# A change to a kernel

A Trainium2 kernel in raw Bass. Each change is traced through the code before it is run; then its result is given, and at the end why.

## The inputs

From the reference program:

~~~python
kernel_name = 'mk_gnn_ffn_d1_gnn_r8_116ae7'
~~~

The reference program's inputs, by name, type and shape:

~~~text
x: float32 [6250, 256]
src: int32 [100000]
dst: int32 [100000]
edge_attr_3: float32 [100000, 3]
L0_gnn_W: float32 [256, 256]
L0_gnn_a_src: float32 [8, 32]
L0_gnn_a_dst: float32 [8, 32]
L0_gnn_edge_W: float32 [256, 3]
L0_gnn_edge_b: float32 [256]
L0_gnn_bias: float32 [256]
L0_ffn_Wr: float32 [256, 8]
L0_ffn_br: float32 [8]
L0_ffn_ln_g: float32 [8, 256]
L0_ffn_ln_b: float32 [8, 256]
L0_ffn_W1: float32 [8, 256, 1024]
L0_ffn_b1: float32 [8, 1024]
L0_ffn_W2: float32 [8, 1024, 256]
L0_ffn_b2: float32 [8, 256]
~~~

## The kernel

This version passes the check below. Parts that the changes do not touch are left out, as marked.

~~~python
from contextlib import ExitStack
import concourse.bass as bass
from concourse import mybir
F32 = mybir.dt.float32
I32 = mybir.dt.int32
ALU = mybir.AluOpType
ACT = mybir.ActivationFunctionType
AX = mybir.AxisListType
ds = bass.ds
P = 128
N, IN, H, D, EF, E = 6250, 256, 8, 32, 3, 100000
X, HID, TOPK = 8, 1024, 2
HD = H * D
KH = IN // P
HW = H * (D + 1)
HS = HD + H
J = -(-N // P)
# ... lines 18 to 20 left out
U = 2
UE = U * P
CS = 8
CT = CS * U
SLOTS = -(-(-(-E // UE) + J - 1) // CS) * CS
PAIRS = SLOTS - J + 1
T = PAIRS * U
NCH = SLOTS // CS
EP = T * P
R = 8
SG = -(-SLOTS // P)
TS = SLOTS * U
HALVES = 2 * NCH
RING, RENC, HJ, OH, OT = 18, 5, 4, 4, 3
LAG = 2 * CS
# ... lines 36 to 43 left out
assert GROUPS * GT == J and SLOTS % CS == 0 and RING % 2 == 0
# ... lines 45 to 50 left out
ACC_WORDS = J * HS
# ... lines 52 to 65 left out
def merge_stats(nc, dve, st, mv, turn, merged, var_made):
# ... lines 67 to 70 left out
    nc.vector.tensor_tensor(mv[:, 1, :], mv[:, 1, :], mv[:, 1, :], ALU.mult).then_inc(merged, 1)
    nc.vector.tensor_scalar(mv[:, 4, :], mv[:, 0, :], 0.5, None, ALU.mult)
    dve.wait_ge(merged, turn * 4 + 4)
    nc.vector.scalar_tensor_tensor(mv[:, 3, :], mv[:, 1, :], IN / 4.0, mv[:, 2, :], ALU.mult, ALU.add).then_inc(var_made, 1)
def prepare(nc, c, d):
    with ExitStack() as ctx:
# ... lines 77 to 86 left out
        class Region:
            def __init__(self, start, end):
                self.at, self.end = start, end
            def take(self, n, rows=slice(0, P)):
# ... lines 91 to 93 left out
        work, lists = Region(H_AT + J * HS, ACC_AT), Region(ACC_AT, REST_AT)
        row = slice(0, 1)
# ... lines 96 to 99 left out
        rhs_h = work.take(KH * HS).rearrange("p (k n) -> p k n", k=KH)
        zeros = work.take(UE)
# ... lines 102 to 112 left out
        dst_rows, src_rows, rel, src_f, ea_rows = (lists.take(SG * n).rearrange("p (g e) -> p g e", g=SG) for n in (UE, UE, UE, UE, (EF + 1) * UE))
        link = lists.take(SG * UE)
# ... lines 115 to 118 left out
        pairs = dict(k=U)
        dst_pairs, src_pairs, ea_pairs = (table.rearrange("(s k) e -> s (k e)", **pairs) for table in (d.dst_rows, d.src_rows, d.ea_rows))
        ps = c.psum
# ... lines 122 to 125 left out
        bank = lambda k: 2 if k == GT - 1 else k % 2
        block = ctx.enter_context(nc.Block())
        @block.gpsimd
        def _(pool):
            ia = dict(allow_small_or_imprecise_dtypes=True)
            pool.iota(c.iota_row[:, :], [[1, P]], base=0, channel_multiplier=0, **ia).then_inc(consts_made, 1)
            pool.iota(c.iota_p[:, :], [[0, 1]], base=0, channel_multiplier=1, **ia).then_inc(consts_made, 1)
# ... lines 133 to 146 left out
        def _(sp):
            with nc.allow_non_contiguous_dma(reason="last target of each edge pair"):
                sp.dma_start(hi_row.bitcast(I32), dst_pairs.rearrange("s e -> e s")[UE - 1:UE, :]).then_inc(hi_loaded, 16)
# ... lines 150 to 162 left out
            def tables(n):
                i, k0, k1 = cuts[n]
                sp.wait_ge(h_copied, i * GT + k1 + 2)
                sp.dma_start(d.h_tab[(i * GT + k0) * P:(i * GT + k1) * P, :].rearrange("(k p) n -> p k n", p=P),
                             h_all[:, (i * GT + k0) * HS:(i * GT + k1) * HS].rearrange("p (k n) -> p k n", k=k1 - k0)).then_inc(rows_stored, 16)
            def attributes(g):
                of = ea_rows[:, g, :].rearrange("p (k f e) -> p k f e", k=U, f=EF + 1)
                to = d.ea_slots[:, g * P:(g + 1) * P, :].rearrange("f p (k e) -> p k f e", k=U)
                for k in range(U):
# ... lines 172 to 185 left out
            with nc.allow_non_contiguous_dma(reason="last target of the slot before"):
                sp.dma_start(prev, d.rel[0:SG * P, UE - 1:UE].rearrange("(g p) e -> p (g e)", p=P)).then_inc(prev_loaded, 16)
            tables(4)
            sp.wait_ge(links_made, 3)
            sp.dma_start(d.link.rearrange("(g p k) e -> p g (k e)", p=P, k=U), link.rearrange("p (g e) -> p g e", g=SG)).then_inc(c.links_stored, 16)
# ... lines 191 to 195 left out
        def _(act):
# ... lines 197 to 199 left out
            for k in range(KH):
                act.dma_start(rhs_h[:, k, 0:HD], d.WT[k * P:(k + 1) * P, :]).then_inc(w_loaded, 16)
            for r in range(4):
                heads = d.ew.rearrange("f (h d) -> f h d", d=D + 1)[:, r % 2 * 4:r % 2 * 4 + 4, 0:D]
                act.dma_start(c.ew[32 * r:32 * r + EF + 1, :].rearrange("f (h d) -> f h d", d=D), heads).then_inc(small_loaded, 16)
# ... lines 205 to 212 left out
            def take_xT(i, k):
                act.wait_ge(xT_made, i * GT + (k + 1))
                act.wait_ge(h_made, i * GT + (k + 1))
                nc.scalar.copy(xT[:, bank(k), :], ps[:, XT + bank(k), 0:IN]).then_inc(xT_copied, 1)
            def take_h(i, k):
                act.wait_ge(h_made, i * GT + (k + 3))
                nc.scalar.copy(h_all[:, ds((i * GT + k) * HS, HS)], ps[:, HB + bank(k), 0:HS]).then_inc(h_copied, 1)
            def turn_back(q):
                act.wait_ge(turned, q + 1)
                to = c.nrel[:, q * 4 * P:(q + 1) * 4 * P].rearrange("p (g s k) -> p g k s", s=P, k=U)
                of = ps[:, VAL + q, 0:4 * P].rearrange("p (g k s) -> p g k s", s=P, k=U)
# ... lines 224 to 240 left out
        def _(pe):
# ... lines 242 to 254 left out
            def turn(i, k):
                pe.wait_ge(xn_made, i * GT + (k + 1))
                pe.wait_ge(xT_copied, i * GT + (k + 1))
                for m in range(KH):
                    last = nc.tensor.transpose(ps[:, XT + bank(k), m * P:(m + 1) * P], xn[:, k, m * P:(m + 1) * P], c.ident[:, :])
                last.then_inc(xT_made, 1)
            def project(i, k):
                pe.wait_ge(xT_copied, i * GT + (k + 3))
                pe.wait_ge(h_copied, i * GT + (k + 1))
                for m in range(KH):
                    last = nc.tensor.matmul(ps[:, HB + bank(k), 0:HS], xT[:, bank(k), m * P:(m + 1) * P], rhs_h[:, m, :],
                                            start=(m == 0), stop=(m == KH - 1))
                last.then_inc(h_made, 1)
            def turn_list(n, rows, made):
                pe.wait_ge(made, 1)
                for q in range(2):
                    if n:
                        pe.wait_ge(turned_back, q + 1)
                    for m in range(4):
                        last = nc.tensor.transpose(ps[:, VAL + q, m * P:(m + 1) * P], rows[:, 2 * q + m // U, m % U * P:(m % U + 1) * P], c.ident[:, :])
# ... lines 275 to 289 left out
        def _(dve):
# ... lines 291 to 293 left out
            nc.vector.tensor_scalar(c.ident[:, :], c.iota_row[:, :], c.iota_p[:, :], None, ALU.is_equal).then_inc(c.consts_ready, 1)
            nc.vector.tensor_scalar(c.tri[:, :], c.iota_row[:, :], c.iota_p[:, :], None, ALU.is_gt).then_inc(c.consts_ready, 1)
            nc.vector.tensor_scalar(p_by32.bitcast(I32), p_int.bitcast(I32), 5, None, ALU.logical_shift_right).then_inc(derived, 1)
            nc.vector.tensor_scalar(p_by8.bitcast(I32), p_int.bitcast(I32), 3, None, ALU.logical_shift_right).then_inc(derived, 1)
            nc.vector.tensor_scalar(c.low_t[:, :], low_row[0:H, :], c.iota_p[0:H, :], None, ALU.is_equal)
# ... lines 299 to 302 left out
            nc.vector.scalar_tensor_tensor(p_low, p_by8_f, -float(H), c.iota_p[:, :], ALU.mult, ALU.add).then_inc(derived, 1)
            nc.vector.tensor_scalar(c.block_ones[:, :], bo_row, p_by32_f, None, ALU.is_equal)
            nc.vector.tensor_scalar(c.tile_mask[:, :], c.iota_row[:, 0:CT], p_by8_f, None, ALU.is_equal)
            dve.wait_ge(derived, 5)
            nc.vector.tensor_scalar(c.low[:, :], c.iota_row[:, 0:H], p_low, None, ALU.is_equal)
# ... lines 308 to 322 left out
            def normalise(i, k):
                if i:
                    dve.wait_ge(xT_made, (i - 1) * GT + (k + 1))
                nc.vector.tensor_scalar(xn[:, k, :], x_all[:, (i * GT + k) * IN:(i * GT + k + 1) * IN], mv[:, 4, k:k + 1],
                                        rs[:, k:k + 1], ALU.subtract, ALU.mult).then_inc(xn_made, 1)
            tiles = rel.rearrange("p g (k e) -> p (g k) e", k=U)
            links = link.rearrange("p (t e) -> p t e", e=P)
            def targets_and_sources():
                dve.wait_ge(tiles_gathered, 16 * 3 * SG)
                dve.wait_ge(j_made, 2)
                nc.vector.tensor_tensor(rel, dst_rows.bitcast(I32), j_col.unsqueeze(2).to_broadcast([P, SG, UE]), ALU.subtract).then_inc(rel_made, 1)
                nc.vector.tensor_copy(src_f, src_rows.bitcast(I32)).then_inc(src_made, 1)
            def same_node():
                dve.wait_ge(rel_made, 1)
                nc.vector.tensor_tensor(links[:, :, 1:P], tiles[:, :, 1:P], tiles[:, :, 0:P - 1], ALU.is_equal).then_inc(links_made, 1)
                nc.vector.memset(links[:, :, 0:1], -BIG).then_inc(links_made, 1)
                for q in range(1, 4):
                    nc.vector.tensor_tensor(ends[:, :, q], rel[:, :, (0, 0, P - 1, P)[q]], rel[:, :, (0, P - 1, P, UE - 1)[q]], ALU.is_equal).then_inc(ends_same, 1)
                dve.wait_ge(links_made, 2)
                nc.vector.tensor_scalar(links[:, :, 1:P], links[:, :, 1:P], -0.5, 2 * BIG, ALU.add, ALU.mult).then_inc(links_made, 1)
            def turn_back(q):
                dve.wait_ge(turned, 2 + q + 1)
                to = c.src[:, q * 4 * P:(q + 1) * 4 * P].rearrange("p (g s k) -> p g k s", s=P, k=U)
                of = ps[:, VAL + q, 0:4 * P].rearrange("p (g k s) -> p g k s", s=P, k=U)
# ... lines 347 to 356 left out
            nc.vector.tensor_copy(rhs_h[:, :, HD:HS], ps[:, WA, 0:KH * H].rearrange("p (k h) -> p k h", k=KH)).then_inc(wa_copied, 1)
# ... lines 358 to 375 left out
            nc.vector.tensor_scalar(j_col_i.bitcast(I32), j_col, float(HS), None, ALU.mult).then_inc(t_made, 1)
            nc.vector.tensor_scalar(j_col, j_col, float(P), None, ALU.mult).then_inc(j_made, 1)
# ... lines 378 to 393 left out
def load_words(nc, row, engine):
    _, values = nc.values_load_multi_w_load_instructions(
        row, engines=(engine,), min_val=0, max_val=(J - 1) * HS,
        skip_runtime_bounds_check_because="t(s) is capped at PAIRS - 1, and s - t(s) lies from 0 to J - 1 as targets lie below N")
    return values
def edges(nc, c, d):
    with ExitStack() as ctx:
        (hd_done, enc_done, red_done, agg_done, back_done, turned, chained, spread, factored, flipped) = semaphores(
            nc, ctx, "g_hd", "g_enc", "g_red", "g_agg", "g_back", "g_turned", "g_chained", "g_spread", "g_factored", "g_flipped")
        (hj_made, relu_done, square_made, oh_made, red_taken, leaky_made, factor_made, exp_made, ex_made, first_kept) = semaphores(
            nc, ctx, "g_hj", "g_relu", "g_square", "g_oh", "g_redtaken", "g_leaky", "g_factor", "g_exp", "g_ex", "g_first")
        (oht_made, prod_made, msg_made, acc_made, alpha_made, scanned, ends_made, chain_scanned, fall_made,
         joined, shifted, diag_made, scale_made, rescaled, cleared, ends_listed) = semaphores(
            nc, ctx, "g_oht", "g_prod", "g_msg", "g_acc", "g_alpha", "g_scanned", "g_ends", "g_cscanned", "g_fall",
            "g_joined", "g_shifted", "g_diag", "g_scale", "g_rescaled", "g_cleared", "g_endl")
        gathered = semaphores(nc, ctx, *[f"g_gat{k}" for k in range(GATS)])
        rel_loaded = semaphores(nc, ctx, *[f"g_rel{b}" for b in range(OT)])
        ea_loaded = semaphores(nc, ctx, "g_ea0", "g_ea1")
        link_loaded = semaphores(nc, ctx, "g_link0", "g_link1")
        h_all = c.h_all
        acc = c.acc
        at, end = H_AT + J * HS, ACC_AT
        def take(n, rows=slice(0, P)):
            nonlocal at
            at += n
            assert at <= end
            return c.arena[rows, at - n:at]
        renc = take(RENC * 2 * 512).rearrange("p (b x e) -> p b x e", b=RENC, x=2)
        oht = take(OT * 4 * UE).rearrange("p (b e) -> p b e", b=OT)
        ea = take(2 * 512).rearrange("p (b e) -> p b e", b=2)
        hj = take(HJ * HD).rearrange("p (b n) -> p b n", b=HJ)
        assert at >= XB_AT + XB * GT * IN
        rows = take(RING * U * HS).rearrange("p (r k n) -> p r k n", r=RING, k=U)
        at, end = REST_AT, ARENA
        oh = take(OH * UE).rearrange("p (b k n) -> p b k n", b=OH, k=U)
        red = take(512)
        alpha, leaky, fwd, top, ex = (take(P) for _ in range(5))
        link = take(2 * (P + 1)).rearrange("p (b e) -> p b e", b=2)
        by_tile, picks = take(2 * CT), take(2 * CT)
        scale = take(H)
        first = take(2)
        heads = slice(0, H)
        chain_link = take(2 * (2 * CT + 1), heads).rearrange("p (b e) -> p b e", b=2)
        c_fwd = take(2 * 2 * CT, heads).rearrange("p (b e) -> p b e", b=2)
        c_top = take(2 * CT, heads)
# ... lines 439 to 444 stand in the diff
        block = ctx.enter_context(nc.Block())
        def parts(ch):
            cut = min(CS, RING - ch * CS % RING)
            return [(0, cut)] + ([(cut, CS)] if cut < CS else [])
        def ring(ch, u0, u1):
            r0 = (ch * CS + u0) % RING
            return rows[:, r0:r0 + u1 - u0, :, :].rearrange("p r k n -> p (r k) n")
        @block.gpsimd
        def _(pool):
            pool.wait_ge(c.rows_stored, 16 * (GROUPS + 1))
            for s in range(SLOTS):
                half = s // 4
                if s % 4 == 0 and half >= 2:
                    pool.wait_ge(gathered[(half - 2) % GATS], ((half - 2) // GATS + 1) * 4 * U * 16)
                if s >= RING:
                    pool.wait_ge(agg_done, s - RING + 1)
                for k in range(U):
                    pool.indirect_dma_start(rows[:, s % RING, k, :], None, d.h_tab[:, :],
                                            bass.IndirectOffsetOnAxis(ap=c.src[:, s * U + k:s * U + k + 1], axis=0)).then_inc(gathered[half % GATS], 16)
        @block.sync
        def _(sp):
            def targets(half):
                if half >= OT:
                    sp.wait_ge(hd_done, 4 * (half - OT + 1))
                    sp.wait_ge(first_kept, (half - OT) // 2 + 1)
                sp.dma_start(oht[:, half % OT, :].rearrange("p (s e) -> p s e", e=UE), d.rel[1 + half * 4:1 + half * 4 + 4, :].partition_broadcast(P)
                             ).then_inc(rel_loaded[half % OT], 16)
            def attributes(half):
                if half >= 2:
                    sp.wait_ge(enc_done, half - 1)
                for r in range(4):
                    y = half * 4 + r // 2 * 2
                    sp.dma_start(ea[32 * r:32 * r + EF + 1, half % 2, :].rearrange("p (s e) -> p s e", e=UE), d.ea_slots[:, y:y + 2, :]
                                 ).then_inc(ea_loaded[half % 2], 16)
            def links(ch):
                if ch >= 2:
                    sp.wait_ge(shifted, ch - 1)
                sp.dma_start(link[:, ch % 2, 0:P], d.link[ch * CT:(ch + 1) * CT, :].unsqueeze(1).to_broadcast([CT, H, P])).then_inc(link_loaded[ch % 2], 16)
                sp.dma_start(chain_link[:, ch % 2, 0:2 * CT], d.ends[ch * 2 * CT:(ch + 1) * 2 * CT].partition_broadcast(H)).then_inc(link_loaded[ch % 2], 16)
            sp.wait_ge(c.lists_stored, 16 * U * SG)
            attributes(0)
# ... lines 486 to 494 left out
            for half in range(2, HALVES):
                attributes(half)
                if half + 1 < HALVES:
                    targets(half + 1)
                if half % 2 and half // 2 + 1 < NCH:
                    links(half // 2 + 1)
            sp.wait_ge(hd_done, SLOTS)
            sp.wait_ge(alpha_made, 2 * NCH)
            for b in range(XB):
                sp.dma_start(c.x2[b], d.x[b * GT * P:(b + 1) * GT * P, :].rearrange("(k p) i -> p k i", p=P)).then_inc(c.x_loaded[b], 16)
            w1 = c.arena[:, W1_AT:W1_AT + W1_WORDS].rearrange("p (k e n) -> p k e n", k=KH, e=X)
            for e in range(X):
                sp.dma_start(w1[:, :, e, :], d.W1[e].rearrange("(k p) n -> p k n", p=P)).then_inc(c.w1_loaded, 16)
        @block.scalar
        def _(act):
            def node_rows(s, js):
                if s >= HJ:
                    act.wait_ge(hd_done, (s - HJ) // 2 * 2 + 2)
                nc.scalar.copy(hj[:, s % HJ, :], h_all[:, ds(js[s % CS], HD)]).then_inc(hj_made, 1)
            def relu(g):
                half, y = divmod(g, 2)
                act.wait_ge(enc_done, half + 1)
                if g >= RENC:
                    act.wait_ge(red_done, (g - RENC) // 4 + 1)
                nc.scalar.activation(renc[:, g % RENC, :, :], ps[:, ENC + 2 * y:ENC + 2 * y + 2, :], ACT.Relu).then_inc(relu_done, 1)
            def one_hot(a):
                if a >= OH:
                    act.wait_ge(agg_done, a - OH + 1)
                for k in range(U):
                    nc.scalar.activation(oh[:, a % OH, k, :], c.iota_row[:, :], ACT.Square, bias=c.nrel[:, a * U + k:a * U + k + 1]).then_inc(square_made, 1)
                act.wait_ge(square_made, U * (a + 1))
                nc.scalar.activation(oh[:, a % OH, :, :], oh[:, a % OH, :, :], ACT.Relu, bias=c.ones[:, 0:1], scale=-1.0).then_inc(oh_made, 1)
            def first_edge(ch):
                act.wait_ge(oht_made, 2 * ch + 1)
                nc.scalar.copy(first[:, ch % 2:ch % 2 + 1], oht[:, 2 * ch % OT, 0:1]).then_inc(first_kept, 1)
            def sums(ch):
                act.wait_ge(red_done, ch + 1)
                nc.scalar.copy(red, ps[:, SM, :]).then_inc(red_taken, 1)
            def by_head(ch):
                act.wait_ge(turned, ch + 1)
                nc.scalar.copy(leaky, ps[:, SM, 0:P]).then_inc(leaky_made, 1)
            def factor(ch):
                act.wait_ge(fall_made, ch + 1)
                nc.scalar.activation(fall, fall, ACT.Exp).then_inc(factor_made, 1)
            def exponent(ch):
                act.wait_ge(shifted, ch + 1)
                nc.scalar.activation(ex, ex, ACT.Exp).then_inc(exp_made, 1)
# ... lines 542 to 548 stand in the diff
            node_rows(1, js)
            for i in range(NCH + 2):
                for k in range(CS):
                    s, a, ch = CS * i + k, CS * i + k - LAG, i - 1
                    if 0 <= ch < NCH:
                        if k == 1:
                            sums(ch)
                        if k == 3:
                            by_head(ch)
                        if k == 5:
                            factor(ch)
                        if k == 6:
                            exponent(ch)
                        if k == 7:
                            weights(ch)
                    if i < NCH:
                        if k in (0, 2, 4, 6):
                            relu(4 * i + k // 2)
                        if k == 1:
                            first_edge(i)
                    if s + 2 < SLOTS:
                        if (s + 2) % CS == 0:
                            js = load_words(nc, c.slot_j[0:1, s + 2:s + 2 + CS], mybir.EngineType.Activation)
                        node_rows(s + 2, js)
                    if 0 <= a + 2 < SLOTS:
                        one_hot(a + 2)
        @block.tensor
        def _(pe):
            def encode(half):
                pe.wait_ge(ea_loaded[half % 2], (half // 2 + 1) * 4 * 16)
                pe.wait_ge(relu_done, 2 * half) if half else None
                for r in range(4):
                    rows_r = slice(32 * r, 32 * r + EF + 1)
                    last = nc.tensor.matmul(ps[:, ENC + r, :], c.ew[rows_r, :], ea[rows_r, half % 2, :], start=True, stop=True)
                last.then_inc(enc_done, 1)
            def expand(s):
                half, u = divmod(s // 2 * 2, 4)
                x = s % 2
                if u == 0 and x == 0:
                    pe.wait_ge(oht_made, half + 1)
                if x == 0:
                    pe.wait_ge(hj_made, s + 2)
                if s >= 2:
                    pe.wait_ge(prod_made, s - 1)
                for y in range(2):
                    last = nc.tensor.matmul(ps[:, HDT + x, y * UE:(y + 1) * UE], hj[:, (s // 2 * 2 + y) % HJ, x * P:(x + 1) * P],
                                            oht[:, half % OT, (u + y) * UE:(u + y + 1) * UE], start=True, stop=True)
                last.then_inc(hd_done, 1)
            def reduce(ch):
                pe.wait_ge(prod_made, CS * (ch + 1))
                if ch:
                    pe.wait_ge(ex_made, ch)
                for x in range(2):
                    for g in range(4):
                        last = nc.tensor.matmul(ps[32 * g:32 * g + 32, SM, :], c.block_ones[:, x * 32:(x + 1) * 32], renc[:, (4 * ch + g) % RENC, x, :],
                                                start=(x == 0), stop=(x == 1))
                last.then_inc(red_done, 1)
# ... lines 606 to 611 stand in the diff
                    pe.wait_ge(prod_made, SLOTS)
                for k in range(U):
                    last = nc.tensor.matmul(ps[:, sums_bank(a), 0:HS], oh[:, a % OH, k, :], rows[:, a % RING, k, :], start=(k == 0), stop=(k == U - 1))
                last.then_inc(agg_done, 1)
            def to_edges(ch):
                pe.wait_ge(red_taken, ch + 1)
                for m in range(4):
                    last = nc.tensor.transpose(ps[:, SM, m * P:(m + 1) * P], red[:, m * P:(m + 1) * P], c.ident[:, :])
                last.then_inc(back_done, 1)
            def to_heads(ch):
                pe.wait_ge(alpha_made, 2 * ch + 2)
                nc.tensor.transpose(ps[:, SM, 0:P], alpha, c.ident[:, :]).then_inc(turned, 1)
            def chain(ch):
                pe.wait_ge(ends_made, ch + 1)
                nc.tensor.matmul(ps[0:H, SM, 0:2 * CT], c.low[:, :], by_tile, start=True, stop=True).then_inc(chained, 1)
            def join(ch):
                pe.wait_ge(chain_scanned, 2 * ch + 2)
                nc.tensor.matmul(ps[:, SM, 0:2 * CT], c.low_t[:, :], c_top, start=True, stop=True).then_inc(spread, 1)
            def factors(ch):
                pe.wait_ge(diag_made, ch + 1)
                nc.tensor.matmul(ps[:, SM, 0:H], c.ones[0:H, :], diag, start=True, stop=True).then_inc(factored, 1)
# ... lines 633 to 639 stand in the diff
                    s, a, ch = CS * i + k, CS * i + k - LAG, i - 1
                    now = 0 <= ch < NCH
                    if i < NCH:
                        expand(s)
                    if 0 <= a < SLOTS:
                        aggregate(a)
                    if now:
                        if k == 0:
                            reduce(ch)
                        if k == 1:
                            to_edges(ch)
                        if k == 2:
                            to_heads(ch)
                        if k == 3:
                            chain(ch)
                        if k == 4:
# ... lines 656 to 662 stand in the diff
                    if i + 1 < NCH and k == 7:
                        encode(2 * i + 2)
        @block.vector
        def _(dve):
            def select(half):
                dve.wait_ge(rel_loaded[half % OT], (half // OT + 1) * 16)
                nc.vector.tensor_scalar(oht[:, half % OT, :], oht[:, half % OT, :], c.iota_p[:, :], None, ALU.is_equal).then_inc(oht_made, 1)
            def product(s):
                g, x = divmod(s, 2)
                dve.wait_ge(relu_done, g + 1)
                dve.wait_ge(hd_done, s + 1)
                part = renc[:, g % RENC, x, :]
# ... lines 675 to 684 stand in the diff
                    dve.wait_ge(c.links_stored, 32)
                    dve.wait_ge(c.rel_stored, 16)
                    dve.wait_ge(ends_listed, 2)
                n = ACC_WORDS // CS
                nc.vector.memset(acc[:, k * n:(k + 1) * n], 0.0).then_inc(cleared, 1)
            def take_sums(a, js):
                if a == 0:
                    dve.wait_ge(cleared, 3 + CS)
                dve.wait_ge(agg_done, a + 1)
                if a:
                    dve.wait_ge(acc_made, a)
                if a % CS == 0 and a:
                    dve.wait_ge(rescaled, 2 * (a // CS))
                a_j = acc[:, ds(js[a % CS], HS)]
                nc.vector.tensor_tensor(a_j, a_j, ps[:, sums_bank(a), 0:HS], ALU.add).then_inc(acc_made, 1)
            def logits(ch):
                dve.wait_ge(back_done, ch + 1)
                for half in (2 * ch, 2 * ch + 1):
                    dve.wait_ge(gathered[half % GATS], (half // GATS + 1) * 4 * U * 16)
                sums = ps[:, SM, :].rearrange("p (m g r h) -> p g m r h", m=4, g=4, r=4)
                for u0, u1 in parts(ch):
                    g0, g1 = u0 // 2, u1 // 2
                    last = nc.vector.tensor_tensor(alpha[:, g0 * 4 * H:g1 * 4 * H].rearrange("p (g m h) -> p g m h", m=4, h=H), sums[:, g0:g1, :, 0, :],
                                                   ring(ch, u0, u1)[:, :, HD:HS].rearrange("p (g m) h -> p g m h", m=4), ALU.add)
                last.then_inc(alpha_made, 1)
                dve.wait_ge(alpha_made, 2 * ch + 1)
                nc.vector.scalar_tensor_tensor(alpha, alpha, 0.2, alpha, ALU.mult, ALU.max).then_inc(alpha_made, 1)
            def running_max(values, ch, n):
                b = ch % 2
                nc.vector.tensor_tensor_scan(fwd, link[:, b, 0:P], values, -BIG, ALU.min, ALU.max).then_inc(scanned, 1)
                dve.wait_ge(scanned, 4 * ch + n + 1)
                nc.vector.tensor_tensor_scan(top[:, ::-1], link[:, b, 1:P + 1][:, ::-1], fwd[:, ::-1], -BIG, ALU.min, ALU.max).then_inc(scanned, 1)
                dve.wait_ge(scanned, 4 * ch + n + 2)
            def tile_ends(ch):
                dve.wait_ge(leaky_made, ch + 1)
                dve.wait_ge(link_loaded[ch % 2], (ch // 2 + 1) * 32)
                running_max(leaky, ch, 0)
                nc.vector.tensor_tensor(by_tile.rearrange("p (t q) -> p t q", q=2), c.tile_mask[:, :].unsqueeze(2).to_broadcast([P, CT, 2]),
                                        ends.unsqueeze(1).to_broadcast([P, CT, 2]), ALU.mult).then_inc(ends_made, 1)
            def chain_tiles(ch):
                b = ch % 2
                before = c_fwd[:, 1 - b, 2 * CT - 1:2 * CT]
                dve.wait_ge(chained, ch + 1)
                nc.vector.tensor_tensor_scan(c_fwd[:, b, :], chain_link[:, b, 0:2 * CT], ps[0:H, SM, 0:2 * CT], before, ALU.min, ALU.max).then_inc(chain_scanned, 1)
# ... lines 729 to 735 left out
            def shift(ch):
                dve.wait_ge(spread, ch + 1)
                nc.vector.tensor_tensor(picks.rearrange("p (q t) -> p q t", q=2), ps[:, SM, 0:2 * CT].rearrange("p (t q) -> p q t", q=2),
                                        c.tile_mask[:, :].unsqueeze(1).to_broadcast([P, 2, CT]), ALU.mult).then_inc(joined, 1)
# ... lines 740 to 743 left out
                nc.vector.tensor_tensor(ex, leaky, top, ALU.subtract).then_inc(shifted, 1)
            def fall_factors(ch):
                dve.wait_ge(factor_made, ch + 1)
                eye = c.ident[0:H, 0:H]
                nc.vector.scalar_tensor_tensor(diag, eye, fall, eye, ALU.mult, ALU.subtract).then_inc(diag_made, 1)
            def node_scale(ch):
                dve.wait_ge(factored, ch + 1)
                dve.wait_ge(first_kept, ch + 1)
                nc.vector.tensor_scalar(scale, ps[:, SM, 0:H], first[:, ch % 2:ch % 2 + 1], 1.0, ALU.mult, ALU.add).then_inc(scale_made, 1)
            def rescale(ch, j):
                dve.wait_ge(scale_made, ch + 1)
                dve.wait_ge(acc_made, CS * ch)
                a_j = acc[:, ds(j, HD)].rearrange("p (h f) -> p h f", h=H)
                nc.vector.tensor_tensor(a_j, a_j, scale.unsqueeze(2).to_broadcast([P, H, D]), ALU.mult).then_inc(rescaled, 1)
                d_j = acc[:, ds(j + HD, H)]
                nc.vector.tensor_tensor(d_j, d_j, scale, ALU.mult).then_inc(rescaled, 1)
            nc.vector.memset(link[:, :, P:P + 1], -BIG).then_inc(cleared, 1)
            nc.vector.memset(chain_link[:, :, 2 * CT:2 * CT + 1], -BIG).then_inc(cleared, 1)
            nc.vector.memset(c_fwd, -BIG).then_inc(cleared, 1)
            select(0)
            select(1)
            dve.wait_ge(c.prev_loaded, 16)
            nc.vector.tensor_tensor(c.ends[:, :, 0], c.prev, c.rel[:, :, 0], ALU.is_equal).then_inc(ends_listed, 1)
            dve.wait_ge(ends_listed, 1)
            nc.vector.tensor_scalar(c.ends, c.ends, -0.5, 2 * BIG, ALU.add, ALU.mult).then_inc(ends_listed, 1)
            dve.wait_ge(cleared, 3)
            for i in range(NCH + 2):
                for k in range(CS):
                    s, a, ch = CS * i + k, CS * i + k - LAG, i - 1
                    now = 0 <= ch < NCH
                    if 0 <= a - 1 < SLOTS:
                        if k == 1:
                            js = load_words(nc, c.slot_j[0:1, a - 1:a - 1 + CS], mybir.EngineType.DVE)
                        take_sums(a - 1, js)
                    if now:
                        if k == 2:
                            logits(ch)
                        if k == 3:
                            tile_ends(ch)
                        if k == 4:
                            chain_tiles(ch)
                        if k == 5:
                            shift(ch)
                            fall_factors(ch)
                        if k == 6:
                            node_scale(ch)
                    if k == 0 and 1 <= ch - 1 < NCH:
                        j = load_words(nc, c.slot_j[0:1, CS * (ch - 1):CS * (ch - 1) + 1], mybir.EngineType.DVE)[0]
# ... lines 792 to 805 stand in the diff
        (den_step, biased, mean_made, x2_made, stats, merged, var_made, sd_made, scale_made, xn_made, xT_made, xT_copied, logits_made, logits_copied) = semaphores(
            nc, ctx, "t_den", "t_biased", "t_mean", "t_x2", "t_stats", "t_merged", "t_var", "t_sd", "t_scale", "t_xn", "t_xT", "t_xTc", "t_lg", "t_lgc")
        x_loaded = c.x_loaded
        x2_stored, xn_stored = semaphores(nc, ctx, *[f"t_x2st{b}" for b in range(XB)]), semaphores(nc, ctx, "t_xnst0", "t_xnst1")
        acc = c.acc
        logits = c.arena[:, LOGITS_AT:LOGITS_AT + J * X]
        GW = GT * IN
        at, end = XB_AT + XB * GT * IN, XB_END
        def take(n):
            nonlocal at
            at += n
            assert at <= end
            return c.arena[:, at - n:at]
        x2 = c.x2
        xn = take(2 * GW).rearrange("p (b k i) -> p b k i", b=2, k=GT)
        xT = take(3 * IN).rearrange("p (b i) -> p b i", b=3)
        st = take(GT * 6).rearrange("p (k s) -> p k s", k=GT)
        mv = take(5 * GT).rearrange("p (s k) -> p s k", k=GT)
        sd, rs, shift = (take(2 * GT).rearrange("p (s k) -> p s k", s=2) for _ in range(3))
        den = take(J * H).rearrange("p (k h) -> p k h", k=J)
        eps2 = take(1)
        at, end = REST_AT, LOGITS_AT
        att = take(GW)
        l_scale = take(J)
        ps = c.psum
        LG = 3
        bank = lambda n: n % 3
        block = ctx.enter_context(nc.Block())
        def group(i):
            return slice(i * GT * P, (i + 1) * GT * P)
        @block.sync
        def _(sp):
            def load(i):
                sp.dma_start(x2[i % XB], d.x[group(i), :].rearrange("(k p) i -> p k i", p=P)).then_inc(x_loaded[i % XB], 16)
            for e in range(W2_LATE, X):
                sp.dma_start(c.w2[:, e], d.W2[e].rearrange("(h p) n -> p h n", p=P)).then_inc(c.w2_loaded, 16)
            for i in range(GROUPS):
                sp.wait_ge(x2_made, i + 1)
                sp.dma_start(d.out[group(i), :].rearrange("(k p) i -> p k i", p=P), x2[i % XB]).then_inc(x2_stored[i % XB], 16)
                if i and i - 1 + XB < GROUPS:
                    sp.wait_ge(x2_stored[(i - 1) % XB], 16 * ((i - 1) // XB + 1))
# ... lines 847 to 851 left out
        def _(act):
# ... lines 853 to 858 left out
            def take_xT(n):
# ... lines 860 to 862 left out
                nc.scalar.copy(xT[:, bank(n), :], ps[:, bank(n), 0:IN]).then_inc(xT_copied, 1)
# ... lines 864 to 879 left out
        def _(pe):
            def turn(n):
# ... lines 882 to 885 left out
                for m in range(KH):
                    last = nc.tensor.transpose(ps[:, bank(n), m * P:(m + 1) * P], xn[:, i % 2, k, m * P:(m + 1) * P], c.ident[:, :])
# ... lines 888 to 901 left out
        def _(dve):
            sums = acc.rearrange("p (k n) -> p k n", n=HS)
            def shares(n, k0, k1):
                nc.vector.tensor_scalar(den[:, k0:k1, :], sums[:, k0:k1, HD:HS], 1e-10, None, ALU.max).then_inc(den_step, 1)
                dve.wait_ge(den_step, 2 * n + 1)
                nc.vector.reciprocal(den[:, k0:k1, :], den[:, k0:k1, :]).then_inc(den_step, 1)
            def add_bias(i):
                dve.wait_ge(x_loaded[i % XB], 16 * (i // XB + 1))
                nc.vector.tensor_tensor(x2[i % XB], x2[i % XB], c.gnn_bias[:, :].unsqueeze(1).to_broadcast([P, GT, IN]), ALU.add).then_inc(biased, 1)
            def mean_of_rows(i):
# ... lines 912 to 914 left out
                nc.vector.tensor_tensor(att.rearrange("p (k h f) -> p k h f", k=GT, h=H), sums[:, i * GT:(i + 1) * GT, 0:HD].rearrange("p k (h f) -> p k h f", h=H),
                                        den[:, i * GT:(i + 1) * GT, :].unsqueeze(3).to_broadcast([P, GT, H, D]), ALU.mult).then_inc(mean_made, 1)
# ... lines 917 to 927 left out
            def scales(i):
# ... lines 929 to 933 left out
                nc.vector.tensor_tensor(shift[:, 0, :], mv[:, 4, :], rs[:, 1, :], ALU.mult).then_inc(scale_made, 1)
                nc.vector.tensor_tensor(l_scale[:, i * GT:(i + 1) * GT], sd[:, 1, :], rs[:, 0, :], ALU.mult).then_inc(scale_made, 1)
                dve.wait_ge(scale_made, 4 * i + 2)
                nc.vector.tensor_scalar(shift[:, 0, :], shift[:, 0, :], -1.0, None, ALU.mult).then_inc(scale_made, 1)
# ... lines 938 to 952 left out
            nc.vector.tensor_tensor(jx(logits), jx(ps[:, LG, 0:J * X]), l_scale.unsqueeze(2).to_broadcast([P, J, X]), ALU.mult).then_inc(logits_copied, 1)
            dve.wait_ge(logits_copied, 1)
            nc.vector.tensor_tensor(jx(logits), jx(logits), c.br[:, :].unsqueeze(1).to_broadcast([P, J, X]), ALU.add).then_inc(logits_copied, 1)
            dve.wait_ge(logits_copied, 2)
def route(nc, c, d):
    with ExitStack() as ctx:
# ... lines 959 to 968 left out
        same, score_, oh1, oh2, rest, total, before, tile_of = (take(C) for _ in range(8))
# ... lines 970 to 976 left out
        over_x = lambda ap: ap.unsqueeze(2).to_broadcast([P, J, X])
        over_j = lambda ap: ap.unsqueeze(1).to_broadcast([P, J, X])
# ... lines 979 to 990 left out
        ps = c.psum
# ... lines 992 to 1034 left out
        def _(dve):
            def choose(values, top, pick, onehot, n):
                nc.vector.tensor_reduce(top, jx(values), AX.X, ALU.max).then_inc(step, 1)
                dve.wait_ge(step, n + 1)
                nc.vector.tensor_tensor(jx(same), jx(values), over_x(top), ALU.is_equal).then_inc(step, 1)
                dve.wait_ge(step, n + 2)
                nc.vector.tensor_tensor(jx(score_), jx(same), over_j(rev), ALU.mult).then_inc(step, 1)
# ... lines 1042 to 1044 left out
                nc.vector.tensor_tensor(jx(onehot), over_j(rev), over_x(pick), ALU.is_equal).then_inc(step, 1)
# ... lines 1046 to 1048 left out
            nc.vector.scalar_tensor_tensor(rest, oh1, -3.0e38, logits, ALU.mult, ALU.add).then_inc(step, 1)
# ... lines 1050 to 1058 left out
            nc.vector.tensor_tensor(gate2, gap, gate1, ALU.mult).then_inc(step, 1)
            dve.wait_ge(ranks, 1)
            for e in range(X):
                nc.vector.tensor_tensor_scan(before[:, e:C:X], c.ones[:, 0:J], ps[:, 1, e:C:X], 0.0, ALU.mult, ALU.add).then_inc(step, 1)
# ... lines 1063 to 1067 left out
            nc.vector.tensor_tensor(m, count.unsqueeze(2).to_broadcast([P, X, J]), tile_start.unsqueeze(1).to_broadcast([P, X, J]),
# ... lines 1069 to 1072 left out
            nc.vector.tensor_tensor_scan(upto, c.ones[:, 0:X], tiles, 0.0, ALU.mult, ALU.add).then_inc(step, 1)
# ... lines 1074 to 1076 left out
            nc.vector.tensor_tensor(u, tile_id.unsqueeze(2).to_broadcast([P, XS_TILES, X]), upto.unsqueeze(1).to_broadcast([P, XS_TILES, X]),
                                    ALU.is_ge).then_inc(step, 1)
            dve.wait_ge(step, 31)
            nc.vector.tensor_scalar(offset, offset, float(P), None, ALU.mult).then_inc(step, 1)
# ... lines 1081 to 1086 left out
            nc.vector.tensor_tensor(oh1, oh1, before, ALU.mult).then_inc(step, 1)
            nc.vector.tensor_tensor(oh2, oh2, before, ALU.mult).then_inc(step, 1)
# ... lines 1089 to 1093 left out
            nc.vector.tensor_scalar(token_here, tile_start, c.iota_p[:, :], None, ALU.add).then_inc(list_step, 1)
            nc.vector.tensor_scalar(pad, c.iota_p[:, :], float(TOPK), float(TOPK * NP + 1), ALU.mult, ALU.add).then_inc(list_step, 1)
            dve.wait_ge(list_step, 3)
            nc.vector.tensor_scalar(tile_i.bitcast(I32), c.place_i[:, :], 7, None, ALU.logical_shift_right).then_inc(list_step, 1)
            for k in range(TOPK):
                nc.vector.tensor_scalar(value[:, k * J:(k + 1) * J], token_here, float(TOPK), float(k + 1), ALU.mult, ALU.add).then_inc(list_step, 1)
# ... lines 1100 to 1102 left out
            nc.vector.scalar_tensor_tensor(row_no, tile_no, -float(P), place, ALU.mult, ALU.add).then_inc(list_step, 1)
            dve.wait_ge(list_step, 8)
            dve.wait_ge(iotas, 4)
            for i in range(COLS // ROWS):
                cols = slice(i * ROWS, (i + 1) * ROWS)
                if i >= 2:
                    dve.wait_ge(picked, (i - 1) * ROWS)
                nc.vector.tensor_tensor(in_tile[:, i % 2], columns.unsqueeze(1).to_broadcast([P, ROWS, LIST_TILES]),
                                        tile_no[:, cols].unsqueeze(2).to_broadcast([P, ROWS, LIST_TILES]), ALU.is_equal).then_inc(tiles_made, 1)
                if i >= 2:
                    dve.wait_ge(listed, (i - 1) * ROWS)
                nc.vector.tensor_tensor(in_row[:, i % 2], c.iota_row[:, :].unsqueeze(1).to_broadcast([P, ROWS, P]),
                                        row_no[:, cols].unsqueeze(2).to_broadcast([P, ROWS, P]), ALU.is_equal).then_inc(rows_made, 1)
            dve.wait_ge(listed, COLS)
            nc.vector.tensor_scalar(unused, ps[:, 2, 0:LIST_TILES], 0.0, pad, ALU.is_equal, ALU.mult).then_inc(list_step, 1)
# ... lines 1118 to 1130 left out
def experts(nc, c, d):
    with ExitStack() as ctx:
# ... lines 1133 to 1140 left out
        def take(n, rows=slice(0, P)):
# ... lines 1142 to 1154 left out
        ps = c.psum
# ... lines 1156 to 1204 left out
        def _(pe):
            def turn_rows(b):
                for m in range(KH):
                    last = nc.tensor.transpose(ps[:, XT + b, m * P:(m + 1) * P], xt[:, b, m * P:(m + 1) * P], c.ident[:, :])
# ... lines 1209 to 1217 left out
            nc.tensor.transpose(ps[:, DOWN, 0:X * HC], c.b1_rows, c.ident[0:X * HC, 0:X * HC]).then_inc(b1_turned, 1)
# ... lines 1219 to 1277 left out
        def _(dve):
# ... lines 1279 to 1283 left out
            def scale(b, e):
                for m in range(KH):
                    last = nc.vector.tensor_scalar(xT[:, b, m * P:(m + 1) * P], ps[:, XT + b, m * P:(m + 1) * P], c.ln_g[:, m, ds(e, 1)],
                                                   c.ln_b[:, m, ds(e, 1)], ALU.mult, ALU.add)
# ... lines 1288 to 1298 left out
            def tile(i, b, prepare_next=True):
# ... lines 1300 to 1315 left out
                nc.vector.tensor_scalar(y[:, b, :], y[:, b, :], gate[:, b:b + 1], None, ALU.mult).then_inc(y_made, 1)
# ... lines 1317 to 1323 left out
def program(nc, d):
    c = Chip()
    with ExitStack() as ctx:
# ... lines 1327 to 1329 left out
        c.psum = ctx.enter_context(nc.psum_tensor("psum", [P, 8, 512], F32))
        c.iota_row = sb("iota_row", [P, P])
        c.iota_p = sb("iota_p", [P, 1])
        c.ident = sb("ident", [P, P])
# ... lines 1334 to 1336 left out
        c.h_all = c.arena[:, H_AT:H_AT + J * HS]
# ... lines 1338 to 1348 left out
        c.src = sb("src", [P, SG * UE], I32)
        c.nrel = sb("nrel", [P, SG * UE])
        c.slot_j = sb("slot_j", [1, SG * P], I32)
        c.gnn_bias = sb("gnn_bias", [P, HD])
# ... lines 1353 to 1365 left out
        d.h_tab = nc.dram_tensor("h_tab", [NP, HS], F32)
        d.slot_j = nc.dram_tensor("slot_j_list", [SG * P], I32)
        d.rel = nc.dram_tensor("rel_list", [1 + SG * P, UE], F32)
        d.link = nc.dram_tensor("link_list", [SG * P * U, P], F32).ap()
        d.ends = nc.dram_tensor("end_list", [SG * P * 4], F32).ap()
        d.ea_slots = nc.dram_tensor("ea_slots", [EF + 1, SG * P, UE], F32)
# ... lines 1372 to 1375 left out
def kernel(**inputs):
# ... lines 1377 to 1387 left out
    a_bd = np.zeros((H, D, 2, H), f)
# ... lines 1389 to 1391 left out
    ew = np.zeros((EF + 1, H, D + 1), f)
    ew[:EF, :, :D] = np.asarray(inputs["L0_gnn_edge_W"]).T.reshape(EF, H, D)
    ew[EF, :, :D] = np.asarray(inputs["L0_gnn_edge_b"]).reshape(H, D)
    ew[EF, :, D] = 1.0
    arrays = {
        "x": x, "src_rows": src.reshape(T, P), "src_cols": np.concatenate([src.reshape(T, P).T, np.zeros((P, R), np.int32)], axis=1), "dst_rows": dst.reshape(T, P),
        "ea_rows": ea.reshape(EF + 1, T, P).swapaxes(0, 1).reshape(T, (EF + 1) * P), "W": W, "WT": W.T, "a_bd": a_bd.reshape(HD, 2 * H), "ew": ew.reshape(EF + 1, HW),
# ... lines 1399 to 1413 left out
~~~

## The check

Each version is built for the chip and then run in the instruction-level simulator with its race detector on. The run must end, and the outputs must be finite and agree with the reference within bounds. A version can fail by a data race, a semaphore race, a deadlock, NaN or inf, wrong values, a read of memory that it has not written, or a refusal by the build. The simulator fills memory that was never written with NaN and refuses most reads of bytes that still belong to an earlier tile.

## Change 1, to the kernel above

~~~diff
--- before.py
+++ after.py
@@ -439,6 +439,7 @@
         fall, diag = take(1, heads), take(H, heads)
         ps = c.psum
         ENC, HDT, AGG, SM = 0, 4, 6, 7
+        EXP = slice(HS, HS + P)
         TAIL = SLOTS - LAG
         sums_bank = lambda a: HDT if a > TAIL and (a - TAIL) % 2 else AGG
         ends = top[:, 0:P:P - 1]
@@ -542,7 +543,7 @@
             def weights(ch):
                 act.wait_ge(flipped, ch + 1)
                 for n, (u0, u1) in enumerate(parts(ch)):
-                    last = nc.scalar.copy(ring(ch, u0, u1)[:, :, HD:HS], ps[:, SM, P + u0 * U * H:P + u1 * U * H].rearrange("p (t h) -> p t h", h=H))
+                    last = nc.scalar.copy(ring(ch, u0, u1)[:, :, HD:HS], ps[:, AGG, HS + u0 * U * H:HS + u1 * U * H].rearrange("p (t h) -> p t h", h=H))
                 last.then_inc(ex_made, 1)
             js = load_words(nc, c.slot_j[0:1, 0:CS], mybir.EngineType.Activation)
             node_rows(0, js)
@@ -606,6 +607,8 @@
             def aggregate(a):
                 pe.wait_ge(oh_made, a + 1)
                 pe.wait_ge(msg_made, a + 1)
+                if a % CS == 0:
+                    pe.wait_ge(ex_made, a // CS + 1)
                 if a:
                     pe.wait_ge(acc_made, a if a <= TAIL else a - 1)
                 if a == TAIL + 1:
@@ -633,7 +636,10 @@
             def to_rows(ch):
                 pe.wait_ge(exp_made, ch + 1)
                 pe.wait_ge(scale_made, ch + 1)
-                nc.tensor.transpose(ps[:, SM, P:2 * P], ex, c.ident[:, :]).then_inc(flipped, 1)
+                if ch:
+                    pe.wait_ge(msg_made, CS * ch)
+                    pe.wait_ge(ex_made, ch)
+                nc.tensor.transpose(ps[:, AGG, EXP], ex, c.ident[:, :]).then_inc(flipped, 1)
             encode(0)
             for i in range(NCH + 2):
                 for k in range(CS):
@@ -656,7 +662,7 @@
                             join(ch)
                         if k == 5:
                             factors(ch)
-                        if k == 6:
+                        if k == 7:
                             to_rows(ch)
                     if i < NCH and k == 3:
                         encode(2 * i + 1)
@@ -675,10 +681,11 @@
                 nc.vector.scalar_tensor_tensor(part, part, c.a_dst[:, x:x + 1], ps[:, HDT + x, :], ALU.add, ALU.mult).then_inc(prod_made, 1)
             def message(a):
                 if a % CS == 0:
-                    dve.wait_ge(ex_made, a // CS + 1)
+                    dve.wait_ge(flipped, a // CS + 1)
                 part = rows[:, a % RING, :, :]
+                share = ps[:, AGG, HS + a % CS * U * H:HS + (a % CS + 1) * U * H].rearrange("p (k h) -> p k h", k=U)
                 nc.vector.tensor_tensor(part[:, :, 0:HD].rearrange("p k (h f) -> p k h f", h=H), part[:, :, 0:HD].rearrange("p k (h f) -> p k h f", h=H),
-                                        part[:, :, HD:HS].unsqueeze(3).to_broadcast([P, U, H, D]), ALU.mult).then_inc(msg_made, 1)
+                                        share.unsqueeze(3).to_broadcast([P, U, H, D]), ALU.mult).then_inc(msg_made, 1)
             def clear_sums(k):
                 if k == 0:
                     dve.wait_ge(c.lists_stored, 16 * U * SG)
@@ -792,14 +799,14 @@
                         rescale(ch - 1, j)
                     if 0 < s <= SLOTS:
                         product(s - 1)
-                    if 0 <= a + 1 < SLOTS:
-                        message(a + 1)
                     if i == 1:
                         clear_sums(k)
                     if k == 1 and 1 <= i < NCH:
                         select(2 * i + 1)
                     if k == 7 and i + 1 < NCH:
                         select(2 * i + 2)
+                    if 0 <= a + 1 < SLOTS:
+                        message(a + 1)
             take_sums(SLOTS - 1, js)
 def attend(nc, c, d):
     with ExitStack() as ctx:
~~~

### Trace

1. Hunks in order.
- `EXP = slice(HS, HS + P)`: names columns 264..391, since HS = 256 + 8 = 264.
- `weights`: the ScalarE source moves from bank SM (7), columns P.., to bank AGG (6), columns HS...
- `aggregate`: adds `pe.wait_ge(ex_made, a // CS + 1)` when a % 8 == 0.
- `to_rows`: the transpose goes to AGG[EXP], with added waits on `msg_made` ≥ 8·ch and `ex_made` ≥ ch when ch > 0.
- `to_rows` moves from k == 6 to k == 7 on PE.
- `message`: waits `flipped` instead of `ex_made`. Its multiplier now comes from PSUM AGG, columns HS + a%8·16, 16 wide, instead of the rows' HD:HS.
- The `message(a + 1)` call moves to the end of the vector step, after `product`, `clear_sums` and `select`.

2. Shapes and bank room. EXP ends at 392 ≤ 512, beside the sums at 0:264, so there is no byte overlap. `share` for a%8 = 7 spans HS+112..HS+128, in range. As (k h) with U = 2 it gives [P,2,8], unsqueezed to [P,2,8,32]. This matches `part[:, :, 0:HD]` as [P,2,8,32]. There is one PSUM tensor input on VectorE, the output is in SBUF, and dtypes are F32. The operands are legal. Column order also matches: old `weights` read P + u·16 + (k h), and `share` reads HS + u·16 + (k h), from the same transpose of `ex`.

3. Does the accumulate flag damage EXP? `aggregate` uses start=(k == 0). The Trainium skill's PSUM page says such a matmul clears the written bits of the whole 2 KiB bank but not the data. So EXP's values survive `aggregate(8ch)` to `aggregate(8ch+7)`. The transpose is not issued in the middle of a group: PE order puts `aggregate(8ch-1)` complete with both k matmuls before `to_rows(ch)`. The values remain right.

4. Does the transpose overwrite EXP too early? `to_rows(ch)` runs at i = ch+1, k = 7, where a = 8(ch+1)+7-16 = 8ch-1. It waits `msg_made` ≥ 8ch, so message(8ch-1) has read its share, and `ex_made` ≥ ch, so weights(ch-1) has read. `take_sums(8ch-2)` is done because `aggregate(8ch-1)` waited `acc_made` ≥ 8ch-1. `take_sums(8ch-1)` comes after message(8ch) in vector order, and that message waits `flipped` ≥ ch+1, so the sum read does not overlap the transpose. These three accesses are ordered.

5. Deadlock for ch = 0, i = 1, k = 7. PE: expand(15), no aggregate since a = -1, then to_rows(0), which needs exp_made ≥ 1 (ScalarE, k = 6) and scale_made ≥ 1 (VectorE node_scale, k = 6). Both come earlier. VectorE: product(14), clear_sums(7), select(4), then message(0) waiting flipped ≥ 1. ScalarE: weights(0) waits flipped ≥ 1. At i = 2, k = 0, aggregate(0) waits msg_made ≥ 1 and ex_made ≥ 1, both from the step before. For ch = 1, aggregate(7) at i = 2, k = 7 needs msg_made ≥ 8 (message(7), k = 6) and acc_made ≥ 7 (take_sums(6), early in k = 7). No cycle appears. In each later chunk before the last the same indices shift by another 8.

6. SM reuse after the move. reduce(ch+1) waits ex_made ≥ ch+1, which implies flipped, which implies scale_made, so node_scale has finished reading SM. Closed by `pe.wait_ge(ex_made, ch)`.

7. Rows' HD:HS: ScalarE `weights` writes them and `aggregate` reads them as part of 0:HS. `message` no longer reads them, and its write covers 0:HD only. The new wait `ex_made ≥ a // CS + 1` covers aggregate. logits(ch) read them earlier, and flipped follows alpha_made. Bytes in rows are ordered.

8. Now AGG as a bank rather than as bytes. Question: which engines can be in bank 6 together? Take ch = 0. After flipped reaches 1, ScalarE runs `nc.scalar.copy(..., ps[:, AGG, HS + ...])`, and VectorE runs message(0) with `share = ps[:, AGG, ...]`. Both are released by the same increment, and neither waits on the other: `message` dropped its `ex_made` wait, and `weights` waits only `flipped`. Both use all 128 partitions. The Trainium skill's PSUM page states that two different engines on one bank and quadrant at once collide, ScalarE-read with VectorE-read included, even at disjoint columns. Nothing orders this pair.

9. Does a second pair exist? At i = 2, k = 0, a = 0: PE `aggregate(0)` waits oh_made ≥ 1, msg_made ≥ 1, ex_made ≥ 1, then writes AGG[0:264]. VectorE in this step has no take_sums (a-1 = -1) and runs product(15), which waits hd_done ≥ 16 from PE's previous step, then message(1). Since 1 % 8 ≠ 0, message(1) has no wait of its own and reads AGG[280:296]. Nothing makes message(1) wait for agg_done ≥ 1, nor aggregate(0) for msg_made ≥ 2.

10. A middle trip, a = 11: aggregate(11) waits msg_made ≥ 12 and acc_made ≥ 11. The latter is take_sums(10), at the head of the same vector step. VectorE then goes on through product to message(12), whose read of AGG has no wait on agg_done ≥ 12. PE write and VectorE read of bank 6 are again unordered, and this recurs for nearly every a with a+1 not a multiple of 8. Could product(s-1) close it? It waits hd_done ≥ s, from expand(s-1), which PE issued before aggregate(a). That orders nothing against aggregate(a). The move of message to the end of the step makes overlap differ in time but adds no edge.

11. Last trips: for a > TAIL, `sums_bank` alternates HDT and AGG. With TAIL = SLOTS-16, odd offsets use bank 4, so aggregates there avoid bank 6, but even offsets still write AGG beside message(a+1). The pair remains.

12. Weighing. Byte-level order, values, shapes and progress all hold on the printed lines. Bank-level order does not. The first unordered pair is weights(0) against message(0), both reading AGG after `flipped` = 1. Next comes aggregate(0) writing AGG against message(1). These lack ordering on every schedule. The forecast is a PSUM bank conflict reported by the race check. The remaining doubt is whether the detector counts disjoint columns or read against read, though a PE write against a VectorE read is the plainest case.

Verdict before the run: it fails with a data race (chance of passing: 10 in 100).

### Result

The version failed with a data race.

~~~text
PsumBankConflict: PSUM bank conflict (core 0): Activation READ(psum) and the earlier DVE READ(psum) both use PSUM bank 6, partitions 0-31, and nothing orders them: the earlier instruction is DVE instruction #237 and engine Activation is only synchronized with DVE instructions through #232.
Prior Instruction I-18717 : DVE TensorTensor wait:S[g_flipped]>=1 out=[dt.float32@arena_set+23176:[[48424, 128], [264, 2], [1, 256]]] in=[dt.float32@arena_set+23176:[[48424, 128], [264, 2], [1, 256]], dt.float32@psum_set+3336:[[4096, 128], [1, 16], [0, 32]]] op=AluOpType.mult  update:S[g_msg]++1
Current Instruction I-5589 : ACT TensorCopy wait:S[g_flipped]>=1 out=[dt.float32@arena_set+23432:[[48424, 128], [264, 16], [1, 8]]] in=[dt.float32@psum_set+3336:[[4096, 128], [1, 128]]]  update:S[g_ex]++1
~~~

## Trying a fix

Step 8 found this pair: the ACT read that updates g_ex is weights(0), and the earlier DVE read #237 that updates g_msg is message(0). Both wait g_flipped>=1 and read bank 6. Steps 9 and 10 give the same slip for aggregate(a) against message(a + 1).

~~~diff
--- before.py
+++ after.py
@@ -639,4 +639,5 @@
                 if ch:
                     pe.wait_ge(msg_made, CS * ch)
+                    pe.wait_ge(acc_made, CS * ch - 1)
                     pe.wait_ge(ex_made, ch)
                 nc.tensor.transpose(ps[:, AGG, EXP], ex, c.ident[:, :]).then_inc(flipped, 1)
@@ -682,5 +683,7 @@
             def message(a):
                 if a % CS == 0:
-                    dve.wait_ge(flipped, a // CS + 1)
+                    dve.wait_ge(ex_made, a // CS + 1)
+                if a:
+                    dve.wait_ge(agg_done, a)
                 part = rows[:, a % RING, :, :]
                 share = ps[:, AGG, HS + a % CS * U * H:HS + (a % CS + 1) * U * H].rearrange("p (k h) -> p k h", k=U)
~~~

`ex_made` puts weights(ch) before message(8ch); `agg_done` ≥ a puts aggregate(a - 1) before message(a), and `msg_made` orders aggregate(a) after it. In the last chunk aggregate(8ch - 1) waits only `acc_made` ≥ 8ch - 2, so to_rows gains 8ch - 1 to follow take_sums(8ch - 2). Deadlock is the new risk, but each awaited aggregate needs only earlier VectorE work, and take_sums opens step 7. An access in a left-out line remains a small doubt. Chance of passing: 88 in 100.

The patched version passed the check.

The run confirms that the patched version, not run on a chip, passes with both hunks together; neither was tested alone. The patch cures the fault and keeps the PSUM read of `share`. It gives up the overlap of `message(8ch)` with `weights(ch)` and of `message(a + 1)` with `aggregate(a)`. Past TAIL, where an odd offset puts the sums in bank 4, the `agg_done` wait orders more than bank 6 needs.

## Why change 1 failed

The deciding rule comes from the Trainium skill's PSUM page: two different engines may not be in one bank and quadrant at once, ScalarE read against VectorE read included. Before the change `message` waited for `ex_made` and took its factors from `rows` in SBUF, so it touched no PSUM.

A chip would be harmed if the two reads overlap, which one increment releasing both makes likely. The same page measures an error on such pairings and mostly wrong data for the colliding readers.

The trace in hindsight. Step 8 decided it. One step is false in part: step 4 holds for every chunk but the last. There `aggregate(8ch-1)` has a = SLOTS - 9, past TAIL = SLOTS - 16, so it waits only `acc_made` ≥ a - 1 = 8ch-2. That does not cover `take_sums(8ch-2)`, which reads bank 6, and no other wait of `to_rows` covers it, so in the failing version that read and the transpose are unordered at bank level; their columns are disjoint. The forecast before the run of change 1 did not rest on it, and the patched version adds the missing wait.

The result settles half of the doubt in step 12: the detector does count read against read. The printed reads share columns 264 to 279, so the run does not show whether disjoint columns count. The fault of steps 9 to 11, `aggregate(a)` writing bank 6 while `message(a + 1)` reads it, was not reached by the run. It follows from the code, and the patched version orders the pair by `agg_done`. Since no run had one wait without the others, the pass does not show that the check would have reported either of these two pairs. No verdict rested on left-out lines.

To carry over. When a change adds an access to a PSUM bank, list every read and write of that bank by any engine, and require an order between each two that are on different engines and share a quadrant, two reads included, whatever columns they use. Two that are released by the same increment have no order from it.
